# A change to a kernel

A Trainium2 kernel in raw Bass. Each change is traced through the code before it is run; then its result is given, and at the end why.

## The inputs

From the reference program:

~~~python
kernel_name = 'mk_adj_preln_d2_adj_r2_84d26c'
_drawn_inputs = setup_inputs
def setup_inputs(seed: int=0):
    np.random.seed(seed)
    _w = jnp.asarray
    def _rec_inputs():
        import jax
        import jax.numpy as jnp
        _gk = jax.random.key(seed)
        x = -0.0005207 + 1.001 * jax.random.normal(jax.random.fold_in(_gk, 1), (4096, 128), jnp.float32)
        _a = jax.random.bernoulli(jax.random.fold_in(_gk, 2), 0.00195312, (4096, 4096))
        _a = jnp.logical_or(_a, jnp.swapaxes(_a, -1, -2))
        _a = jnp.logical_or(_a, jnp.eye(4096, dtype=bool))
        adj = _a.astype(jnp.int32)
        return (x, adj)
    x, adj = _rec_inputs()
    def _L0_gnn_setup():
        import math
        import jax, jax.numpy as jnp
        import numpy as np
        N = 4096
        F_IN = 128
        F_OUT = 128
        key = jax.random.key(seed)
        ks = jax.random.split(key, 9)
        s = 1.0 / math.sqrt(F_IN)
        return {'x': jax.random.normal(ks[0], (N, F_IN), dtype=jnp.float32), 'adj': jax.random.randint(ks[1], (N, N), 0, 2, dtype=jnp.int32), 'Wq': jax.random.uniform(ks[2], (F_OUT, F_IN), jnp.float32, -s, s), 'bq': jax.random.uniform(ks[3], (F_OUT,), jnp.float32, -s, s), 'Wk': jax.random.uniform(ks[4], (F_OUT, F_IN), jnp.float32, -s, s), 'bk': jax.random.uniform(ks[5], (F_OUT,), jnp.float32, -s, s), 'Wv': jax.random.uniform(ks[6], (F_OUT, F_IN), jnp.float32, -s, s), 'bv': jax.random.uniform(ks[7], (F_OUT,), jnp.float32, -s, s)}
    _L0_gnn_all = _L0_gnn_setup()
    _L0_gnn_in = {k: v for k, v in _L0_gnn_all.items() if k in ('Wq', 'bq', 'Wk', 'bk', 'Wv', 'bv')}
    del _L0_gnn_all
    def _L1_gnn_setup():
        import jax, jax.numpy as jnp
        import numpy as np
        NEG_INF = -9000000000000000.0
        key = jax.random.key(seed)
        k1, k2, k3, k4 = jax.random.split(key, 4)
        N, F = (4096, 128)
        node = jax.random.normal(k1, (N, F), dtype=jnp.float32)
        adj = jax.random.randint(k2, (N, N), 0, 2, dtype=jnp.int32)
        W = jax.random.normal(k3, (F, F), dtype=jnp.float32) * (1.0 / np.sqrt(F))
        a = jax.random.normal(k4, (2 * F, 1), dtype=jnp.float32) * (1.0 / np.sqrt(F))
        return {'node': node, 'adj': adj, 'W': W, 'a': a}
    _L1_gnn_all = _L1_gnn_setup()
    _L1_gnn_in = {k: v for k, v in _L1_gnn_all.items() if k in ('W', 'a')}
    del _L1_gnn_all
    return {'x': x, 'adj': adj, 'L0_gnn_Wq': _L0_gnn_in['Wq'], 'L0_gnn_bq': _L0_gnn_in['bq'], 'L0_gnn_Wk': _L0_gnn_in['Wk'], 'L0_gnn_bk': _L0_gnn_in['bk'], 'L0_gnn_Wv': _L0_gnn_in['Wv'], 'L0_gnn_bv': _L0_gnn_in['bv'], 'L1_gnn_W': _L1_gnn_in['W'], 'L1_gnn_a': _L1_gnn_in['a']}
def setup_inputs(seed=0):
    import zlib
    import numpy as np
    out = dict(_drawn_inputs(seed))
    spreads = {}
    factors = {'L0_gnn_Wq': 5.81, 'L0_gnn_bq': 8.0, 'L0_gnn_Wk': 5.347, 'L0_gnn_bk': 8.0}
    for name, (base, spread) in spreads.items():
        noise = np.random.default_rng([zlib.crc32(name.encode()), seed]).standard_normal(out[name].shape)
        drawn = base * np.exp(spread * noise) if base else spread * noise
        out[name] = jnp.asarray(drawn.astype(out[name].dtype))
    for name, factor in factors.items():
        out[name] = (out[name] * factor).astype(out[name].dtype)
    return out
~~~

## The kernel

This version passes the check below. Parts that the changes do not touch are left out, as marked.

~~~python
from contextlib import ExitStack
import concourse.bass as bass
from concourse import mybir
DT = mybir.dt
F32, F32R, BF16, FP8, I32, U32, U16, U8 = DT.float32, DT.float32r, DT.bfloat16, DT.float8e4, DT.int32, DT.uint32, DT.uint16, DT.uint8
ALU = mybir.AluOpType
ACT = mybir.ActivationFunctionType
AX = mybir.AxisListType
N = 4096
D = 128
T = N // D
NC = T // 4
PART = 1024
NP = N // PART
NEG = -9000000000000000.0
LEAK = 0.01
EPS = 1e-5
MAGIC = 1597463007.0
LOWEST = -3.4028235e38
# ... lines 20 to 22 left out
SAFE = 40.0
PIECES = [slice(4 * c, 4 * c + 4) for c in range(NC - 1)] + [slice(T - 4, T - 2), slice(T - 2, T)]
NP2 = len(PIECES)
class Steps:
    def __init__(self, eng, sem, base=0):
        self.eng, self.sem, self.base, self.n = eng, sem, base, 0
# ... lines 29 to 33 left out
    def do(self, ins):
        self.mark(ins)
        self.wait()
# ... lines 37 to 39 left out
def low_half(words):
    return words.bitcast(BF16)[:, 0::2]
def high_half(words):
    return words.bitcast(BF16)[:, 1::2]
def norm_and_project(nc, tag, ident, eps, x_sb, stats, xc, hT, hooks, jobs, job_sems, pp, x_in):
    def sem(name):
        return ctx.enter_context(nc.semaphore(f"{tag}_{name}"))
# ... lines 47 to 49 left out
    with ExitStack() as ctx:
# ... lines 51 to 56 left out
        block = ctx.enter_context(nc.Block())
# ... lines 58 to 61 left out
        def _(sp):
            hook("sync", sp)
        @block.gpsimd
        def _(pool):
            hook("gpsimd", pool)
            def normalise(c):
                pool.wait_ge(inverse_ready, c + 1)
                for t in range(4 * c, 4 * c + 4):
                    last = nc.gpsimd.tensor_scalar(xc[:, t, :], x_sb[:, t, :], shift[:, t:t + 1], rstd[:, t:t + 1],
                                                   ALU.add, ALU.mult)
                last.then_inc(h_ready, 1)
            for c in range(NC):
                normalise(c)
            hook("gpsimd_end", pool)
        @block.scalar
        def _(act):
            hook("scalar", act)
            def roots(c):
                act.wait_ge(var_ready, c + 1)
                cs = slice(4 * c, 4 * c + 4)
                nc.scalar.activation(root[:, cs], moments[:, cs, 1], ACT.Sqrt, bias=eps[:]).then_inc(root_ready, 1)
            def hT_out(c):
                act.wait_ge(transposed, c + 1)
                nc.scalar.activation(hT[:, 512 * c:512 * c + 512], pt[c % 2][:], ACT.Relu).then_inc(hT_ready, 1)
            roots(0)
            roots(1)
            hT_out(0)
            roots(2)
            for c in range(NC):
                if c + 1 < NC:
                    hT_out(c + 1)
                for j, job in enumerate(jobs):
                    n = J * c + j
                    act.wait_ge(product, n + 1)
                    job[1](pp[n % PRODUCTS], c).then_inc(high_out, 1)
                    if j == 0 and c + 3 < NC:
                        roots(c + 3)
                hook("scalar_chunk", act, c)
        @block.vector
        def _(dve):
            steps = Steps(dve, own)
            hook("vector", dve, steps)
            def moments_of(c):
                dve.wait_ge(x_in[c], 16)
                for t in range(4 * c, 4 * c + 4):
                    last = nc.vector.bn_stats(bn[:, t, :], x_sb[:, t, :])
                steps.do(last)
                for t in range(4 * c, 4 * c + 4):
                    last = nc.vector.bn_aggr(moments[:, t, :], bn[:, t, :])
                last.then_inc(var_ready, 1)
            def inverse(c):
                dve.wait_ge(root_ready, c + 1)
                cs = slice(4 * c, 4 * c + 4)
                steps.do(nc.vector.reciprocal(rstd[:, cs], root[:, cs]))
                nc.vector.tensor_scalar(shift[:, cs], moments[:, cs, 0], -1.0, None, ALU.mult).then_inc(inverse_ready, 1)
            for c in range(2):
                moments_of(c)
                inverse(c)
            hook("vector_early", dve, steps)
            moments_of(2)
            inverse(2)
            for c in range(NC):
                if c + 3 < NC:
                    moments_of(c + 3)
                for j, job in enumerate(jobs):
                    n = J * c + j
                    dve.wait_ge(high_out, highs * c + j + 1)
                    job[2](pp[n % PRODUCTS], c).then_inc(product_read, 1)
                    if j == 0 and c + 3 < NC:
                        inverse(c + 3)
                hook("vector_chunk", dve, steps, c)
        @block.tensor
        def _(pe):
            def to_hT(c):
                pe.wait_ge(h_ready, c + 1)
                if c >= 2:
                    pe.wait_ge(hT_ready, c - 1)
                for b in range(4):
                    last = nc.tensor.transpose(pt[c % 2][:, D * b:D * b + D], xc[:, 4 * c + b, :], ident[:])
                last.then_inc(transposed, 1)
            hook("tensor", pe)
            to_hT(0)
            hook("tensor_early", pe)
            for c in range(NC):
                if c + 1 < NC:
                    to_hT(c + 1)
                if c == 0:
                    hook("tensor_first", pe)
                pe.wait_ge(hT_ready, c + 1)
                for j, job in enumerate(jobs):
                    n = J * c + j
                    if n >= PRODUCTS:
                        pe.wait_ge(product_read, n - PRODUCTS + 1)
                    job[0](pp[n % PRODUCTS], c).then_inc(product, 1)
                hook("tensor_chunk", pe, c)
def build(nc, x, adj, wq, bq, wk, bk, wv, bv, w1, a1, out):
# ... lines 158 to 163 left out
    with ExitStack() as whole:
        def sb(ctx, name, shape, dt):
            return ctx.enter_context(nc.sbuf_tensor(name, shape, dt))
        def pb(ctx, name, shape, dt=F32):
            return ctx.enter_context(nc.psum_tensor(name, shape, dt))
        def sem(name):
            return whole.enter_context(nc.semaphore(name))
        ident = sb(whole, "ident", [D, D], F32)
        ones = sb(whole, "ones", [D, D], F32)
        eps = sb(whole, "eps", [D, 1], F32)
        w_next = sb(whole, "w_next", [D, D], F32)
        wa = sb(whole, "wa", [D, 3], F32)
        wa_rep = sb(whole, "wa_rep", [D, D], F32)
        bv_rep = sb(whole, "bv_rep", [D, D], F32)
        x_sb = sb(whole, "x_sb", [D, T, D], F32)
        stats = dict(bn=sb(whole, "bn", [D, T, 6], F32), moments=sb(whole, "moments", [D, T, 2], F32),
                     root=sb(whole, "root", [D, T], F32), rstd=sb(whole, "rstd", [D, T], F32), shift=sb(whole, "shift", [D, T], F32))
        row_max = sb(whole, "row_max", [D, 4, NP], F32)
        neg_max = sb(whole, "neg_max", [D, 4], F32)
# ... lines 183 to 193 left out
        words_in = [sem("words_in_even"), sem("words_in_odd")]
# ... lines 195 to 202 left out
        v_parts = sb(whole, "v_parts", [D, T, 2, D], BF16)
# ... lines 204 to 207 left out
        scores = [sb(whole, f"scores{i}", [D, N], F32) for i in range(2)]
        v1 = [q_parts[:, T * (D + 1) * i:T * (D + 1) * (i + 1)].rearrange("p (t f) -> p t f", f=D + 1) for i in range(2)]
# ... lines 210 to 212 left out
        big = [over_k[0][:], scores[1][:].bitcast(U32), over_k[1][:],
# ... lines 214 to 220 left out
        top = sb(whole, "top", [D, 2], F32)
        top_turned = sb(whole, "top_turned", [2, 1], F32)
        top_diag = sb(whole, "top_diag", [2, 2], F32)
        flag = sb(whole, "flag", [D, 1], I32)
# ... lines 225 to 227 left out
        spare = [pb(whole, f"spare{i}", [D, 512]) for i in range(4)]
# ... lines 229 to 236 left out
        def sign_bytes(par, src, t, strips=slice(0, 4)):
            return nc.scalar.activation(by_key_tile(lower[par], t)[:, strips], strips_of(src, strips), ACT.Sign,
                                        bias=s_col[:, t, 1:2], saturate=False)
# ... lines 240 to 242 left out
        def load_mask(sp, g, b, par):
            dst = upper[par][:, PART * b:PART * b + PART].bitcast(BF16).rearrange("w (c i) -> w c i", i=D)
            sp.dma_start(dst, mask_dram[g, b], transpose=True).then_inc(words_in[par], 16)
# ... lines 246 to 257 left out
        def split_words(pool, c, i):
            halves = chunk(v1[i], c).bitcast(BF16)
            return nc.gpsimd.tensor_tensor(halves[:, :, 0::2], chunk(v1[i], c), halves[:, :, 1::2], ALU.subtract)
        def weigh_words(c, i):
            return nc.vector.scalar_tensor_tensor(out=v1[i][:, 4 * c:4 * c + 4, 0:D], in0=chunk(h_sb, c), scalar=0.0,
                                                  in1=v1[i][:, 4 * c:4 * c + 4, D].unsqueeze(2).to_broadcast([D, 4, D]),
                                                  op0=ALU.max, op1=ALU.mult)
        def hw_add(c):
            return nc.vector.tensor_tensor(chunk(x_sb, c), chunk(x_sb, c), spare[c % 4][:].rearrange("p (t f) -> p t f", f=D), ALU.add)
        with ExitStack() as first:
            ident_half = sb(first, "ident_half", [D, D], BF16)
            mask_bytes = [sb(first, f"mask_bytes{i}", [D, N], U8) for i in range(2)]
            q_strip = [sb(first, f"q_strip{i}", [D, 2, D], F32R) for i in range(2)]
            def half(h):
                return slice(N // 2 * h, N // 2 * h + N // 2)
# ... lines 273 to 278 left out
            with ExitStack() as c1:
# ... lines 280 to 284 left out
                bias = sb(c1, "bias", [D, 3], F32)
# ... lines 286 to 297 left out
                def constants(pool):
                    pool.memset(eps[:], EPS).then_inc(const_ready, 1)
                    pool.memset(ident[:], 0.0).then_inc(const_ready, 1)
# ... lines 301 to 303 left out
                    pool.memset(ones[:], 1.0).then_inc(const_ready, 1)
# ... lines 305 to 402 left out
                norm_and_project(nc, "first", ident, eps, x_sb, stats, xc, hT,
# ... lines 404 to 407 left out
                                 (sem("first_high_out"), product_read), spare, x_in)
# ... lines 409 to 422 left out
            s1_made, s1_out, last_half, last_att = sem("s1_made"), sem("s1_out"), sem("last_half_scaled"), sem("last_att_ready")
            last_parts, last_x = sem("last_elu_parts"), sem("last_x_ready")
            weighed, hw_added = sem("weighed"), sem("hw_added")
# ... lines 426 to 431 stand in the diff
# ... lines 432 to 445 left out
            with ExitStack() as c2:
# ... lines 447 to 454 left out
                att_neg = sb(c2, "att_neg", [D, D], F32)
                att_exp = sb(c2, "att_exp", [D, D], F32)
                ps_s = [pb(c2, f"ps_s{i}", [D, PART]) for i in range(2)]
                ps_t = spare[0:3]
                ps_a = spare[3][:, 0:2 * D].rearrange("p (k f) -> p k f", k=2)
# ... lines 460 to 466 stand in the diff
                    return not isinstance(c, int) or 0 <= 4 * c + b + off < T
                def at(c, b, off):
                    return (c + (b + off) // 4, (b + off) % 4)
                def strip_cols(n):
                    return bass.ds(n * D, D) if not isinstance(n, int) else slice(n * D, n * D + D)
                def all_periods(eng, period):
                    for b in range(4):
                        period(0, b)
                    with eng.Fori(1, NC - 1) as c:
                        for b in range(4):
# ... lines 477 to 484 stand in the diff
# ... lines 485 to 525 left out
                    for b in range(4):
# ... lines 527 to 534 stand in the diff
                            pool.wait_ge(m_stored[b % 2], 16 * (s // 2) if isinstance(s, int) else 32 * c + 16 * (b // 2))
# ... lines 536 to 551 left out
                    def add_halves(s):
# ... lines 553 to 556 left out
                        nc.gpsimd.tensor_tensor(acc_sb[:, 0, :], acc_sb[:, 0, :], acc_sb[:, 1, :], ALU.add).then_inc(halves_added, 1)
                        pool.wait_ge(halves_added, s + 1)
                        nc.gpsimd.tensor_tensor(att[:], acc_sb[:, 0, :], bv_rep[:], ALU.add).then_inc(att_ready, 1)
                    def add_elu(s):
# ... lines 561 to 565 left out
                        nc.gpsimd.tensor_tensor(xs, xs, att_exp[:], ALU.add).then_inc(epi_done, 1)
# ... lines 567 to 617 left out
                    normalise(4)
                    normalise(5)
                    for c in range(NC):
                        pool.wait_ge(weighed, c + 1)
                        split_words(pool, c, 0)
# ... lines 623 to 634 stand in the diff
                        k = EXP_ORDER[i]
                        sc = scores[bn % 2][:, part(k)]
                        nc.scalar.activation(sc, sc, ACT.Exp, bias=neg_max[:, bn:bn + 1],
                                             accum_out=row_sum[:, bn, k:k + 1]).then_inc(exp_done, 1)
                    def copy_pT(s, i):
                        act.wait_ge(t_done, TURNS * s + i + 1)
                        wait(act, pv_done, 8 * (s - 1) + i + 1)
                        nc.scalar.activation(pT_high[i][:], ps_t[i % 3][:], ACT.Copy).then_inc(pT_ready, 1)
                    def copy_hiT(s, u):
# ... lines 644 to 646 left out
                        nc.scalar.activation(hiT[k][:, half_of], ps_t[(2 + u) % 3][:].bitcast(BF16)[:, half_of],
                                             ACT.Copy).then_inc(hiT_ready, 1)
                    def acc_copy(s, b):
# ... lines 650 to 652 left out
                        nc.scalar.activation(acc_sb[:], ps_a, ACT.Copy, scale=inv_by_parity[:, b % 2:b % 2 + 1]).then_inc(acc_out, 1)
                    def elu_exp(s):
                        act.wait_ge(att_ready, s + 1)
                        wait(act, epi_done, s)
                        nc.scalar.activation(att_neg[:], att[:], ACT.Relu, scale=-1.0).then_inc(att_cut, 1)
                        nc.scalar.activation(att_pos[:], att[:], ACT.Relu)
                        act.wait_ge(att_cut, s + 1)
                        nc.scalar.activation(att_exp[:], att_neg[:], ACT.Exp, scale=-1.0).then_inc(att_exp_ready, 1)
                    def copy_q(n, par):
                        if not (isinstance(n, int) and n < 2):
                            act.wait_ge(s_ready, 4 * (n - 2) + 4)
                        nc.scalar.activation(q_strip[par][:, 0, :], q_hi[:, strip_cols(n)], ACT.Copy).then_inc(q_ready, 1)
                        nc.scalar.activation(q_strip[par][:, 1, :], q_lo[:, strip_cols(n)], ACT.Copy).then_inc(q_ready, 1)
# ... lines 666 to 698 left out
                    def s_out_of(p):
# ... lines 700 to 704 left out
                        nc.scalar.activation(s_col[:, tiles, :], s3, ACT.Copy).then_inc(s_out, 1)
                    def early_signs(p):
                        act.wait_ge(s_out, p + 1)
                        act.wait_ge(s1_out, 1)
# ... lines 709 to 716 left out
                    nc.scalar.activation(att_neg[:], att[:], ACT.Relu, scale=-1.0).then_inc(att_cut, 1)
                    nc.scalar.activation(att_pos[:], att[:], ACT.Relu)
                    act.wait_ge(att_cut, T)
                    nc.scalar.activation(att_exp[:], att_neg[:], ACT.Exp, scale=-1.0).then_inc(last_parts, 1)
                    hT_out(2)
                    act.wait_ge(s1_made, 1)
                    nc.scalar.activation(s1_row[:, 0:512], spare[2][:], ACT.Copy).then_inc(s1_out, 1)
# ... lines 724 to 733 left out
                    nc.scalar.activation(s1_row[:, 512:1024], ps_s3[1], ACT.Copy).then_inc(s1_out, 1)
                    for c in range(LOW_VECTOR, LOW_EARLY):
                        for t in range(4 * c, 4 * c + 4):
                            last = nc.scalar.activation(v1[1][:, t, 0:D], h_sb[:, t, :], ACT.Relu, scale=v1[1][:, t, D:D + 1])
# ... lines 738 to 745 stand in the diff
                        dve.wait_ge(s_ready, 4 * n + k + 1)
                        nc.vector.memset(gate[:, NP * bn + k:NP * bn + k + 1], 0.0)
                        nc.vector.tensor_tensor_reduce(
                            out=scores[bn % 2][:, part(k)], in0=ps_s[k % 2][:], in1=mask[bn % 2][:, part(k)], scale=1.0,
                            scalar=LOWEST, op0=ALU.add, op1=ALU.max, accum_out=row_max[:, bn, k:k + 1]).then_inc(masked, 1)
# ... lines 751 to 754 left out
                    def turned_low(s, i):
                        dve.wait_ge(pT_ready, 2 * s + i + 1)
                        nc.vector.tensor_tensor(pT_low[i][:], ps_t[i % 3][:], pT_high[i][:], ALU.subtract).then_inc(pT_low_ready, 1)
                    def low_part(s, b, k):
# ... lines 759 to 761 left out
                        nc.vector.tensor_tensor(low[k][:], p, high_half(p), ALU.subtract).then_inc(low_done, 1)
# ... lines 763 to 773 left out
                    tail = Steps(dve, tail_own)
# ... lines 775 to 806 left out
                    def last_attention():
# ... lines 808 to 817 left out
                        nc.vector.scalar_tensor_tensor(out=att[:], in0=ps_a[:, 0, :], scalar=inv, in1=acc_sb[:, 0, :],
                                                       op0=ALU.mult, op1=ALU.add).then_inc(last_att, 1)
                    def last_elu():
# ... lines 821 to 824 left out
                        nc.vector.tensor_tensor(xs, xs, att_exp[:], ALU.add).then_inc(last_x, 1)
# ... lines 826 to 839 left out
                    def period(c, b):
# ... lines 841 to 844 left out
                        if not has(c, b, -1):
# ... lines 846 to 850 left out
                            find_max(s + 1, bn)
# ... lines 852 to 860 stand in the diff
                        else:
                            low_part(s, b, 1)
                            low_part(s, b, 2)
                            turned_low(s, 0)
# ... lines 865 to 870 left out
                        if isinstance(c, int) and s == T - 3:
                            dve.wait_ge(var_made, 1)
                            first_guess(FIRST)
                            tail.wait()
# ... lines 875 to 903 left out
                    dve.wait_ge(words_in[0], 64)
# ... lines 905 to 914 left out
                    nc.vector.tensor_scalar(hT_diag[:], ident[:], hT_total[:], None, ALU.mult).then_inc(top_ready, 1)
# ... lines 916 to 918 left out
                    tail.do(nc.vector.tensor_reduce(out=top_turned[:], in_=ps_s2[0:2, 0:D], axis=AX.X, op=ALU.max))
                    nc.vector.tensor_scalar(top_diag[:], ident[0:2, 0:2], top_turned[:], None, ALU.mult).then_inc(top_d, 1)
                    dve.wait_ge(scaled_ready, 1)
                    dve.wait_ge(signs_ready, 1)
# ... lines 923 to 933 stand in the diff
                        wait(pe, masked, 4 * n + k - 1)
                        high, rest = q_strip[par][:, 0, :], q_strip[par][:, 1, :]
                        for h in range(2):
                            col = slice(PART * k + 512 * h, PART * k + 512 * h + 512)
# ... lines 938 to 942 left out
                    def turn(s, b, i, times_before):
# ... lines 944 to 946 left out
                        for t in range(4):
                            col = 512 * (6 + i) + D * t
# ... lines 949 to 979 left out
                    def tile_times_v(i, n):
                        j = PV_ORDER[i]
                        t = 4 * j + n
                        first, final = i == 0 and n == 0, i == NC - 1 and n == 3
# ... lines 984 to 1051 left out
                    def hw_product(c):
                        wait(pe, hw_added, c - 3)
                        for b in range(4):
                            last = nc.tensor.matmul(spare[c % 4][:, D * b:D * b + D], hT2[:, 512 * c + D * b:512 * c + D * b + D],
                                                    w_next[:], start=True, stop=True)
                        last.then_inc(hw_made, 1)
# ... lines 1058 to 1065 left out
                    for p in range(2, NP2 - 1):
# ... lines 1067 to 1069 left out
                        if 2 <= p < 6:
                            if p == 4:
                                pe.wait_ge(s1_out, 1)
# ... lines 1073 to 1090 stand in the diff
            sums_out, epi2, stored = sem("sums_out"), sem("result_ready"), [sem("even_results_stored"), sem("odd_results_stored")]
            own2 = sem("second_vector_steps")
            g_adj, g_mask, g_max, g_exp, g_split = (sem(f"g_{n}") for n in ("adj_in", "mask_ready", "max", "exp", "split"))
            g_t, g_pT, g_pv, g_acc, g_out, g_stored = (
# ... lines 1095 to 1101 stand in the diff
                z_top = sb(c4, "z_top", [D, T], F32)
# ... lines 1103 to 1108 left out
                recip = sb(c4, "recip", [D, 1], F32)
# ... lines 1110 to 1122 stand in the diff
                block = c4.enter_context(nc.Block())
                F_STEPS = 6
                G_STEPS = 5
                def last_of(s):
                    return isinstance(s, int) and s == T - 1
# ... lines 1128 to 1133 stand in the diff
                    with eng.If(way == 0):
# ... lines 1135 to 1140 stand in the diff
                            sp.dma_start(out_tiles[g, b // 2, b % 2], res[b % 2][:]).then_inc(stored[b % 2], 16)
                        def body(g, par, more=True):
                            for b in range(4):
                                store(g, b)
                                if more:
                                    load_mask(sp, g + 2, b, par)
                        for i, cs in enumerate(S1_CHUNKS):
                            sp.wait_ge(s1_stored[i], 16 * (cs.stop - cs.start))
                            row = s1_dram[cs.start:cs.stop].rearrange("c t p -> (c t p)")
                            sp.dma_start(s1_row[:, 512 * cs.start:512 * cs.stop], row.partition_broadcast(D)).then_inc(s1_in[i], 16)
                        body(0, 0)
                        body(1, 1)
                        with sp.Fori(1, NC // 2 - 1) as h:
                            body(2 * h, 0)
                            body(2 * h + 1, 1)
                        body(NC - 2, 0, False)
                        body(NC - 1, 1, False)
# ... lines 1158 to 1163 stand in the diff
                            s = 4 * c + b
                            wait(sp, g_mask, s)
                            sp.dma_start(adj_g, adj_tiles[c, b // 2, b % 2]).then_inc(g_adj, 16)
                            sp.wait_ge(g_out, s + 1)
                            sp.dma_start(out_tiles[c, b // 2, b % 2], res[0][:]).then_inc(g_stored, 16)
                        for b in range(4):
                            strip(0, b)
                        with sp.Fori(1, NC) as c:
                            for b in range(4):
                                strip(c, b)
                        sp.wait_ge(g_stored, 16 * T)
# ... lines 1175 to 1180 stand in the diff
                            split_words(pool, c, 1).then_inc(low_split, 1)
# ... lines 1182 to 1187 stand in the diff
                            hw_add(c)
                    def fast(dve):
                        steps = Steps(dve, own2)
                        s1 = s_col[:, :, 0]
# ... lines 1192 to 1195 left out
                        nc.vector.scalar_tensor_tensor(out=ac[:, 1, :], in0=s1, scalar=LEAK, in1=z_top[:],
                                                       op0=ALU.mult, op1=ALU.subtract).then_inc(prep_exp, 1)
                        first_steps = steps.n
                        for c in range(LOW_EARLY, NC):
                            weigh_words(c, 1).then_inc(weighed2, 1)
                        def cut(g, par, b):
                            s = 4 * g + b
                            if b == 0:
                                dve.wait_ge(words_in[par], 64 * (g // 2 + 1) if isinstance(g, int) else 32 * g + (64 if par == 0 else 32))
# ... lines 1205 to 1210 left out
                            if isinstance(g, int) and g == 1 and b == 0:
                                dve.wait_ge(vector_second, 1)
# ... lines 1213 to 1268 left out
                    def general(dve):
# ... lines 1270 to 1273 left out
                        for c in range(NC + 1):
                            if c < NC:
                                wait(dve, g_spread, c - 1)
                                for b in range(4):
                                    last = nc.vector.tensor_scalar(pT_g[c % 2][:, D * b:D * b + D], ident[:],
                                                                   s_col[:, 4 * c + b, 1:2], None, ALU.mult)
# ... lines 1280 to 1286 stand in the diff
                            steps = Steps(dve, g_own, G_STEPS * s)
                            dve.wait_ge(g_adj, 16 * s + 16)
                            src = adj_g.rearrange("p (g w k) -> p g k w", w=D, k=2)
                            nc.vector.tensor_scalar(mask_g.rearrange("p (g k w) -> p g k w", w=D, k=2), src,
# ... lines 1291 to 1311 stand in the diff
                            steps.do(nc.vector.tensor_tensor(numer[:], acc_g[:, 0], acc_g[:, 1], ALU.add))
                            nc.vector.scalar_tensor_tensor(out=res[0][:], in0=numer[:], scalar=inv_sum[:, 1:2], in1=tile_of(x_sb, s),
                                                           op0=ALU.mult, op1=ALU.add).then_inc(g_out, 1)
# ... lines 1315 to 1317 left out
                            strip(s)
# ... lines 1319 to 1324 stand in the diff
                        act.wait_ge(ac_ready, 1)
# ... lines 1326 to 1336 left out
                        def body(g, par, more=True):
                            if more:
# ... lines 1339 to 1343 left out
                                nc.scalar.activation(s1_block[:], s1_row[:, src], ACT.Copy).then_inc(row_copied, 1)
# ... lines 1345 to 1363 left out
                    def general(act):
# ... lines 1365 to 1398 stand in the diff
                                        last.then_inc(upper_done, 1)
# ... lines 1400 to 1406 left out
                        body(NC - 1, 1)
# ... lines 1408 to 1414 stand in the diff
                            wait(pe, g_acc, s)
                            for j in range(NC + 1):
                                if j < NC:
# ... lines 1418 to 1432 stand in the diff
                        with pe.Fori(1, T) as s:
# ... lines 1434 to 1449 left out
~~~

## The check

Each version is built for the chip and then run in the instruction-level simulator with its race detector on. The run must end, and the outputs must be finite and agree with the reference within bounds. A version can fail by a data race, a semaphore race, a deadlock, NaN or inf, wrong values, a read of memory that it has not written, or a refusal by the build. The simulator fills memory that was never written with NaN and refuses most reads of bytes that still belong to an earlier tile.

## Change 1, to the kernel above

~~~diff
--- before.py
+++ after.py
@@ -426,6 +426,7 @@
             top_ready, top_t, top_d, top_b = sem("top_ready"), sem("top_turned"), sem("top_diag_ready"), sem("top_spread")
             var_made, seed_made, pool_tail = sem("variances_made"), sem("seeds_made"), sem("tail_pool_steps")
             low_weighed, low_by_scalar = sem("low_weighed"), sem("low_weighed_by_scalar")
+            low_split, flag_ready = sem("low_split"), sem("flag_ready")
             EARLY = slice(0, 2)
             FIRST, MIDDLE, LAST = slice(0, 24), slice(24, 30), slice(30, 32)
             LOW_EARLY = 6
@@ -460,7 +461,6 @@
                 turned_x = [ps_s[0][:, 512 * i:512 * i + 512] for i in range(2)]
                 ps_s3 = [ps_s[1][:, 512 * i:512 * i + 512] for i in range(2)]
                 ps_s2 = ps_s3[0]
-                block = c2.enter_context(nc.Block())
                 def part(k):
                     return slice(PART * k, PART * k + PART)
                 def has(c, b, off):
@@ -477,8 +477,7 @@
                             period(c, b)
                     for b in range(4):
                         period(NC - 1, b)
-                @block.sync
-                def _(sp):
+                def first_layer_sync(sp):
                     def load(c, b, h):
                         sp.wait_ge(bytes_ready, 2 * (4 * c + b - 1) + h + 1)
                         sp.dma_start(adj_sb[h], adj_halves[c, b // 2, b % 2, h]).then_inc(adj_in[h], 16)
@@ -527,8 +526,7 @@
                         load_mask(sp, 1, b, 1)
                     for i, cs in enumerate(S1_CHUNKS):
                         store_s1(cs, i)
-                @block.gpsimd
-                def _(pool):
+                def first_layer_gpsimd(pool):
                     def make_bytes(c, b):
                         s = 4 * c + b
                         if not (isinstance(s, int) and s < 2):
@@ -623,12 +621,11 @@
                         if c == NC - 2:
                             for n in range(LOW_VECTOR):
                                 pool.wait_ge(low_weighed, n + 1)
-                                split_words(pool, n, 1)
+                                split_words(pool, n, 1).then_inc(low_split, 1)
                     for c in range(LOW_VECTOR, LOW_EARLY):
                         pool.wait_ge(low_by_scalar, c - LOW_VECTOR + 1)
-                        split_words(pool, c, 1)
-                @block.scalar
-                def _(act):
+                        split_words(pool, c, 1).then_inc(low_split, 1)
+                def first_layer_scalar(act):
                     def exps(n, bn, i):
                         if i == 0:
                             act.wait_ge(max_ready, n + 1)
@@ -738,8 +735,7 @@
                         last.then_inc(low_by_scalar, 1)
                     for t in range(LATE_EARLY):
                         sign_bytes(0, s1_row, t, LATE)
-                @block.vector
-                def _(dve):
+                def first_layer_vector(dve):
                     def add_mask(n, bn, k):
                         dve.wait_ge(mask_ready, 2 * n + k // 2 + 1)
                         wait(dve, t_done, TURNS * (n - 2) + (3, 4, 6, 2)[k])
@@ -852,9 +848,9 @@
                             low_part(s, b, 2)
                         elif ahead:
                             turned_low(s, 0)
-                            turned_low(s, 1)
                             low_part(s, b, 1)
                             add_mask(s + 1, bn, 2)
+                            turned_low(s, 1)
                             low_part(s, b, 2)
                             add_mask(s + 1, bn, 3)
                             find_max(s + 1, bn)
@@ -923,11 +919,10 @@
                     cut_lower(0, 0).then_inc(lower_ready, 1)
                     dve.wait_ge(top_b, 1)
                     tail.do(nc.vector.tensor_copy(top[:], ps_s2[:, 0:2]))
-                    tail.do(nc.vector.tensor_scalar(flag[:], top[:, 1:2], SAFE, None, ALU.is_le))
+                    nc.vector.tensor_scalar(flag[:], top[:, 1:2], SAFE, None, ALU.is_le).then_inc(flag_ready, 1)
                     dve.wait_ge(lower_ready, 1)
                     cut_upper(0, 0).then_inc(parts_ready, 1)
-                @block.tensor
-                def _(pe):
+                def first_layer_tensor(pe):
                     def make_scores(n, par, k):
                         if k == 0:
                             pe.wait_ge(q_ready, 2 * n + 2)
@@ -1073,18 +1068,23 @@
                             hw_product(p - 2)
                         if p + 2 < NP2:
                             turn_h(p + 2)
+                    def unused_products(n):
+                        for _ in range(n):
+                            nc.tensor.matmul(turned_x[0][:, 0:2 * D], ident_half[:], v_parts[:, 0, :, :], start=True, stop=True)
                     s_products(NP2 - 1)
                     pe.wait_ge(s_out, NP2 - 1)
                     s1_product(1, ps_s3[1])
                     hw_product(4)
+                    hw_product(5)
+                    unused_products(12)
                     pe.wait_ge(top_ready, 1)
                     nc.tensor.transpose(ps_s2[0:2, 0:D], top[:], ident[:])
                     nc.tensor.matmul(ps_s2[:, D:2 * D], ones[:], hT_diag[:], start=True, stop=True).then_inc(top_t, 1)
-                    hw_product(5)
+                    hw_product(6)
                     pe.wait_ge(top_d, 1)
                     nc.tensor.matmul(ps_s2[:, 0:2], ones[0:2, :], top_diag[:], start=True, stop=True).then_inc(top_b, 1)
-                    for c in range(6, NC):
-                        hw_product(c)
+                    hw_product(7)
+                    unused_products(16)
         if True:
             prep_exp, ac_ready = sem("prep_exponents"), sem("ac_ready")
             row_copied, strip_done, upper_done = sem("row_copied"), sem("strip_summed"), sem("last_upper_summed")
@@ -1095,7 +1095,7 @@
                 sem(f"g_{n}") for n in ("transposed", "pT_ready", "pv_done", "acc_out", "out_ready", "stored"))
             g_own, g_high, g_diag, g_spread = sem("g_vector_steps"), sem("g_h_high"), sem("g_s2_diag"), sem("g_s2_spread")
             g_s2 = sem("g_s2_row_ready")
-            weighed2, low_split, vector_second = sem("low_weighed_by_vector"), sem("low_split"), sem("second_vector_signs")
+            weighed2, vector_second = sem("low_weighed_by_vector"), sem("second_vector_signs")
             with ExitStack() as c4:
                 ac = sb(c4, "ac", [D, 2, T], F32)
                 scalar_gate = sb(c4, "scalar_gate", [D, 2], F32)
@@ -1110,13 +1110,13 @@
                 numer = sb(c4, "numer", [D, D], F32)
                 res = [sb(c4, f"res{i}", [D, D], F32) for i in range(2)]
                 ps_x = [[pb(c4, f"ps_x{i}{k}", [D, D + 1, 2]) for k in range(2)] for i in range(2)]
-                ps_t = spare[0:2]
-                ps_a = spare[2][:, 0:2 * D].rearrange("p (k f) -> p k f", k=2)
+                ps_g = spare[0:2]
+                ps_ga = spare[2][:, 0:2 * D].rearrange("p (k f) -> p k f", k=2)
                 pT_g = [sb(c4, f"g_pT{i}", [D, 512], F32) for i in range(2)]
                 VECTOR_SECOND = 12
                 s2_row = s1_row
                 acc_g = sums[0][:, 0].rearrange("p f k -> p (f k)")[:, 0:2 * D].rearrange("p (k f) -> p k f", k=2)
-                scores = big[0].bitcast(F32)
+                scores_g = big[0].bitcast(F32)
                 adj_g = big[1].bitcast(I32)
                 mask_g = big[2][:, 0:N // 2].bitcast(BF16)
                 h_parts = big[3].bitcast(BF16).rearrange("p (t k f) -> p t k f", k=2, f=D)
@@ -1128,6 +1128,7 @@
                 def tile_of(m, s):
                     return m[:, s, :] if isinstance(s, int) else m[:, bass.ds(s, 1), :].rearrange("p o f -> p (o f)")
                 def choose(eng, fast, general):
+                    eng.wait_ge(flag_ready, 1)
                     way = eng.value_load(flag[0:1, 0:1], min_val=0, max_val=1)
                     with eng.If(way == 1):
                         fast(eng)
@@ -1135,6 +1136,7 @@
                         general(eng)
                 @block.sync
                 def _(sp):
+                    first_layer_sync(sp)
                     def fast(sp):
                         def store(g, b):
                             sp.wait_ge(epi2, 4 * g + b + 1)
@@ -1158,6 +1160,8 @@
                         for b in range(2):
                             sp.wait_ge(stored[b], 16 * T // 2)
                     def general(sp):
+                        for words in words_in:
+                            sp.wait_ge(words, 64)
                         for i, cs in enumerate(S1_CHUNKS):
                             sp.wait_ge(s1_stored[i], 16 * (cs.stop - cs.start))
                         def strip(c, b):
@@ -1175,6 +1179,7 @@
                     choose(sp, fast, general)
                 @block.gpsimd
                 def _(pool):
+                    first_layer_gpsimd(pool)
                     def fast(pool):
                         for n, c in enumerate(range(LOW_EARLY, NC)):
                             pool.wait_ge(weighed2, n + 1)
@@ -1182,6 +1187,7 @@
                     choose(pool, fast, lambda pool: None)
                 @block.vector
                 def _(dve):
+                    first_layer_vector(dve)
                     def add_last_hw(dve):
                         for c in range(4, NC):
                             dve.wait_ge(hw_made, c + 1)
@@ -1280,7 +1286,7 @@
                                 last.then_inc(g_diag, 1)
                             if c >= 1:
                                 dve.wait_ge(g_spread, c)
-                                last = nc.vector.tensor_copy(s2_row[:, 512 * c - 512:512 * c], ps_t[(c - 1) % 2][:])
+                                last = nc.vector.tensor_copy(s2_row[:, 512 * c - 512:512 * c], ps_g[(c - 1) % 2][:])
                         last.then_inc(g_s2, 1)
                         dve.wait_ge(g_s2, 1)
                         def strip(s):
@@ -1291,21 +1297,21 @@
                                                     0.0, NEG, ALU.is_le, ALU.mult).then_inc(g_mask, 1)
                             wait(dve, g_t, 8 * s)
                             s1 = s_col[:, s, 0:1] if isinstance(s, int) else s_col[:, bass.ds(s, 1), 0]
-                            steps.do(nc.vector.tensor_scalar(scores, s2_row[:], s1, None, ALU.add))
-                            steps.do(nc.vector.scalar_tensor_tensor(out=scores, in0=scores, scalar=LEAK, in1=scores,
+                            steps.do(nc.vector.tensor_scalar(scores_g, s2_row[:], s1, None, ALU.add))
+                            steps.do(nc.vector.scalar_tensor_tensor(out=scores_g, in0=scores_g, scalar=LEAK, in1=scores_g,
                                                                     op0=ALU.mult, op1=ALU.max))
                             dve.wait_ge(g_mask, s + 1)
                             nc.vector.memset(gate[:, 0:1], 0.0)
                             for k in range(NP):
                                 part = slice(PART * k, PART * k + PART)
                                 ins = nc.vector.tensor_tensor_reduce(
-                                    out=scores[:, part], in0=scores[:, part], in1=mask_g[:, part], scale=1.0, scalar=LOWEST,
+                                    out=scores_g[:, part], in0=scores_g[:, part], in1=mask_g[:, part], scale=1.0, scalar=LOWEST,
                                     op0=ALU.add, op1=ALU.max, accum_out=row_max[:, 0, k:k + 1])
                             steps.do(ins)
                             nc.vector.tensor_reduce(out=neg_max[:, 0:1], in_=row_max[:, 0, :], axis=AX.X, op=ALU.max,
                                                     negate=True).then_inc(g_max, 1)
                             dve.wait_ge(g_exp, s + 1)
-                            nc.vector.tensor_tensor(low_half(scores), scores, high_half(scores), ALU.subtract).then_inc(g_split, 1)
+                            nc.vector.tensor_tensor(low_half(scores_g), scores_g, high_half(scores_g), ALU.subtract).then_inc(g_split, 1)
                             steps.do(nc.vector.reciprocal(inv_sum[:, 1:2], row_sum[:, 0, 0:1]))
                             dve.wait_ge(g_acc, s + 1)
                             wait(dve, g_stored, 16 * s)
@@ -1319,6 +1325,7 @@
                     choose(dve, fast, general)
                 @block.scalar
                 def _(act):
+                    first_layer_scalar(act)
                     def fast(act):
                         act.wait_ge(prep_exp, 1)
                         nc.scalar.activation(ac[:], ac[:], ACT.Exp).then_inc(ac_ready, 1)
@@ -1365,34 +1372,37 @@
                         nc.scalar.activation(h_parts[:, :, 0, :], h_sb[:], ACT.Relu).then_inc(g_high, 1)
                         def strip(s):
                             act.wait_ge(g_max, s + 1)
-                            nc.scalar.activation(scores, scores, ACT.Exp, bias=neg_max[:, 0:1],
+                            nc.scalar.activation(scores_g, scores_g, ACT.Exp, bias=neg_max[:, 0:1],
                                                  accum_out=row_sum[:, 0, 0:1]).then_inc(g_exp, 1)
                             for j in range(NC):
                                 act.wait_ge(g_t, 8 * s + j + 1)
                                 wait(act, g_pv, 8 * s + j - 1)
-                                nc.scalar.activation(pT_g[j % 2][:], ps_t[j % 2][:], ACT.Copy).then_inc(g_pT, 1)
+                                nc.scalar.activation(pT_g[j % 2][:], ps_g[j % 2][:], ACT.Copy).then_inc(g_pT, 1)
                             act.wait_ge(g_pv, 8 * s + 8)
                             wait(act, g_out, s)
-                            nc.scalar.activation(acc_g, ps_a, ACT.Copy).then_inc(g_acc, 1)
+                            nc.scalar.activation(acc_g, ps_ga, ACT.Copy).then_inc(g_acc, 1)
                         strip(0)
                         with act.Fori(1, T) as s:
                             strip(s)
                     choose(act, fast, general)
                 @block.tensor
                 def _(pe):
+                    first_layer_tensor(pe)
                     def fast(pe):
                         def body(g, par):
                             for b in range(4):
                                 s = 4 * g + b
                                 pe.wait_ge(parts_ready, s + 1)
                                 wait(pe, sums_out, s - 1)
+                                if isinstance(s, int) and s == 1:
+                                    pe.wait_ge(s1_out, 2)
                                 if not isinstance(s, int):
-                                    nc.tensor.matmul(ps_t[0][:, 0:1], v1[0][:, 0, 0:D // 2].bitcast(BF16), v1[0][:, 0, 0:1].bitcast(BF16)[:, 0:1],
+                                    nc.tensor.matmul(ps_g[0][:, 0:1], v1[0][:, 0, 0:D // 2].bitcast(BF16), v1[0][:, 0, 0:1].bitcast(BF16)[:, 0:1],
                                                      start=True, stop=True)
                                 for k, m in enumerate((upper[par], lower[par])):
                                     for t in range(T):
-                                        if isinstance(s, int) and s == 0 and k == 1 and t % 4 == 0 and t // 4 >= LOW_EARLY:
-                                            pe.wait_ge(low_split, t // 4 - LOW_EARLY + 1)
+                                        if isinstance(s, int) and s == 0 and k == 1 and t % 4 == 0:
+                                            pe.wait_ge(low_split, t // 4 + 1)
                                         last = nc.tensor.matmul(ps_x[b % 2][k][:], by_key_tile(m, t)[:, b], v1[k][:, t, :].bitcast(BF16),
                                                                 start=(t == 0), stop=(t == T - 1))
                                     if k == 0 and last_of(s):
@@ -1408,7 +1418,7 @@
                     def general(pe):
                         for c in range(NC):
                             pe.wait_ge(g_diag, c + 1)
-                            nc.tensor.matmul(ps_t[c % 2][:], ones[:], pT_g[c % 2][:], start=True, stop=True).then_inc(g_spread, 1)
+                            nc.tensor.matmul(ps_g[c % 2][:], ones[:], pT_g[c % 2][:], start=True, stop=True).then_inc(g_spread, 1)
                         pe.wait_ge(g_s2, 1)
                         def strip(s):
                             pe.wait_ge(g_split, s + 1)
@@ -1418,15 +1428,15 @@
                                     wait(pe, g_pT, 8 * s + j - 1)
                                     for i in range(4):
                                         col = 512 * j + D * i
-                                        last = nc.tensor.transpose(ps_t[j % 2][:, D * i:D * i + D], scores[:, col:col + D], ident[:])
+                                        last = nc.tensor.transpose(ps_g[j % 2][:, D * i:D * i + D], scores_g[:, col:col + D], ident[:])
                                     last.then_inc(g_t, 1)
                                 if j >= 1:
                                     pe.wait_ge(g_pT, 8 * s + j)
                                     for i in range(4):
                                         words = pT_g[(j - 1) % 2][:, D * i:D * i + D]
                                         t = 4 * (j - 1) + i
-                                        nc.tensor.matmul(ps_a, high_half(words), h_parts[:, t, :, :], start=(t == 0), stop=False)
-                                        last = nc.tensor.matmul(ps_a[:, 0, :], low_half(words), h_parts[:, t, 0, :], start=False,
+                                        nc.tensor.matmul(ps_ga, high_half(words), h_parts[:, t, :, :], start=(t == 0), stop=False)
+                                        last = nc.tensor.matmul(ps_ga[:, 0, :], low_half(words), h_parts[:, t, 0, :], start=False,
                                                                 stop=(t == T - 1))
                                     last.then_inc(g_pv, 1)
                         strip(0)
~~~

### Trace

Step 1, the hunks in order.
- 426: `low_split` and `flag_ready` become semaphores made before c2.
- 460: the `nc.Block()` of c2 is removed.
- 477, 527, 623, 738, 923: the five engine bodies become functions `first_layer_*`. Both printed `split_words(pool, ..., 1)` calls gain `.then_inc(low_split, 1)`.
- 852: `turned_low(s, 1)` moves behind `add_mask(s + 1, bn, 2)`.
- 923 (flag): `tail.do(...)` becomes a plain instruction with an increment of `flag_ready`.
- 1073: `unused_products` is added, writing `turned_x[0][:, 0:256]`, and the `hw_product` calls are reordered.
- 1095 to 1115: `low_split` leaves the later list; `ps_t`, `ps_a`, `scores` become `ps_g`, `ps_ga`, `scores_g`.
- 1128 onward: `choose` waits for `flag_ready`; each engine calls its first-layer function before `choose`; the general sync path waits for `words_in`.
- 1365 onward: PE fast waits `s1_out` 2 at s = 1, and `low_split` `t // 4 + 1` for every chunk at s = 0, k = 1. The rest are renames.

Step 2, names. The first-layer functions are now called after the c4 names are bound, so a closure over a rebound name would read the new object. `copy_hiT` reads `ps_t[(2 + u) % 3]`, which needs three entries; c4 would have bound two, and the rename to `ps_g` prevents that. `scores[bn % 2]` needs the list, and `scores_g` prevents the clash. `part` inside the general strip is assigned inside that function, so it stays local. The left-out lines may hold other names; no printed one clashes.

Step 3, the flag. `choose` reads `flag[0:1, 0:1]` after `eng.wait_ge(flag_ready, 1)`, and the only printed increment rides on the `tensor_scalar` that writes `flag`. Its input `top` comes from `tail.do(nc.vector.tensor_copy(top[:], ...))`, which waits. Vector itself also waits in `choose`. This closes at the new wait line.

Step 4, `low_split` values. Pool increments LOW_VECTOR times in the c == 6 trip, then once for each chunk from LOW_VECTOR to LOW_EARLY - 1, making 6. Pool fast adds chunks 6 and 7, making 8. PE waits 1 at t = 0, 4 at t = 12, 8 at t = 28. Chunk order equals increment order, so chunk c is covered by c + 1. The `v1[1]` reads at k = 1 are covered by that wait.

Step 5, what the removed block ordered for `v1[0]`. The end of the c2 block separated the first layer's compute on every engine from the c4 block. Pool's printed lines are:
`for c in range(NC):`
`pool.wait_ge(weighed, c + 1)`
`split_words(pool, c, 0)`
and the next line is the diff's `if c == NC - 2:`. There is no `then_inc` on the split of half 0. `split_words` writes `halves[:, :, 0::2]`, that is, the low bf16 of every word in chunk c of `v1[0]`.

Step 6, the reader. In PE fast, s = 0, the waits are `parts_ready` 1 and `wait(pe, sums_out, s - 1)`; the s == 1 wait does not apply. Then k = 0 with t = 0..31 issues `nc.tensor.matmul(ps_x[0][0][:], ..., v1[0][:, t, :].bitcast(BF16), ...)`. The moving operand covers both halves of all 129 words, the low ones included. The new wait is guarded by `k == 1`, so none of the 32 matmuls of k = 0 stands behind it.

Step 7, can another chain order it? `parts_ready` and `flag_ready` are incremented by Vector. An order from Pool needs a Pool increment at or after the half-0 split. After `normalise(5)` the printed Pool stream contains only half-0 splits without increments and half-1 splits incrementing `low_split`. The sole printed waiter on `low_split` is the k = 1 line, and the name was not available to the first layer before this change. Vector's `scaled_ready` and `signs_ready` waits have left-out producers, but a Pool producer would have to sit before line 618, ahead of the splits.

Take c = 7. Vector increments `weighed` to 8, Pool may still be in the c = 6 trip doing LOW_VECTOR half-1 splits, and then does split(7, 0). Vector meanwhile proceeds to `cut_upper(0, 0).then_inc(parts_ready, 1)` with no Pool wait shown. PE may therefore read t = 28..31 of `v1[0]` while Pool writes. Chunks 0 to 6 lack an edge as well. The Trainium skill's overview page says engines run in parallel and synchronise only through semaphores, so elapsed time gives no order.

Step 8, could left-out lines of PE fast hold a wait before `body(0, 0)`? Lines 1400 to 1406 stand between the `upper_done` increment and `body(NC - 1, 1)`. They must carry the `sums_out` increment and the earlier body calls. A wait there on a Pool semaphore would have had no increment to rely on except `low_split`, which the diff would show as a moved use. A `low_split` wait before the first body would also make the k = 1 guard pointless. The unordered pair stands.

Step 9, reuse of c2 memory. `ps_s` (four banks) is released when c2 closes, and `ps_x` may take those banks. `ps_x[1]` against the scalar read of `ps_s3[1]` is covered by `pe.wait_ge(s1_out, 2)`. If `ps_x[0]` falls on `ps_s[0]`, the earlier PE writes are on the same queue, and some readers are left out. In SBUF, c4 tiles such as `ac` and `res` may fall on `att_neg` and `att_exp`. Vector's `last_elu` reads `att_exp` earlier on the queue that writes `ac`; addresses are not shown, so this stays open.

Step 10, `unused_products`. Operands are bf16 `ident_half` and `v_parts[:, 0, :, :]`, 256 columns into a 512-column bank: legal for PE. Whether readers of `turned_x[0]` have finished before the first 12 depends on left-out waits. `hw_product(7)` waits `hw_added` 4, and `hw_product(6)` waits 3. `add_last_hw` starts at chunk 4, so chunks 0 to 3 are added earlier on Vector and no printed cycle arises, although `top_d` stands between them.

Step 11, the moved `turned_low(s, 1)`. `add_mask` with k = 2 waits `t_done` `TURNS * (s - 1) + 6`, a count of the previous strip. It also waits `s_ready` for k = 2; the PE order in that period is left out, so a cycle cannot be shown. The operands do not change.

Step 12, weighing. The firmest finding is the `v1[0]` pair: Pool's half-0 splits have no increment, and the PE k = 0 matmuls have no wait that leads to them, on every schedule, now that the block boundary is gone. If the timing is unlucky the values could differ too, but the race detector should report the unordered pair first. The memory reuse of step 9 would be the same class. Forecast: a data race.

Verdict before the run: it fails with a data race (chance of passing: 8 in 100).

### Result

The version read memory that it had not written, or went out of bounds.

~~~text
RuntimeError: Attempt to read data for sbuf tensor ident_half (id: 48) accessed memory that's potentially conflicting with
  - ac (line 166, 
~~~

## Trying a fix

The message is cut after `ac (line 166, `; that line is the one inside `sb` and names no reader. It says `ident_half` was read where the bytes also belong to `ac`. `ident_half` belongs to `first`; `ac` is the first tile of c4 and takes its place. The late printed reader is the added `unused_products(16)`. Vector raises `flag_ready` after `top_b`, then may write `ac` in `fast`; PE still has `hw_product(7)` and these 16 matmuls. The first 12 precede `top_b`. The repair needs operands that outlive `first`: `ident` and `ones`, in `whole`, as bf16, still 256 columns. A wait before `ac` would hold up the second layer. The same loss of the block boundary left the pair of steps 5 to 7, so Pool's half-0 splits now increment and PE waits.

~~~diff
--- before.py
+++ after.py
@@ -428,4 +428,5 @@
             low_weighed, low_by_scalar = sem("low_weighed"), sem("low_weighed_by_scalar")
             low_split, flag_ready = sem("low_split"), sem("flag_ready")
+            words_split = sem("words_split")
             EARLY = slice(0, 2)
             FIRST, MIDDLE, LAST = slice(0, 24), slice(24, 30), slice(30, 32)
@@ -618,5 +619,5 @@
                     for c in range(NC):
                         pool.wait_ge(weighed, c + 1)
-                        split_words(pool, c, 0)
+                        split_words(pool, c, 0).then_inc(words_split, 1)
                         if c == NC - 2:
                             for n in range(LOW_VECTOR):
@@ -1071,5 +1072,5 @@
                     def unused_products(n):
                         for _ in range(n):
-                            nc.tensor.matmul(turned_x[0][:, 0:2 * D], ident_half[:], v_parts[:, 0, :, :], start=True, stop=True)
+                            nc.tensor.matmul(turned_x[0][:, 0:2 * D], high_half(ident[:]), ones[:].bitcast(BF16), start=True, stop=True)
                     s_products(NP2 - 1)
                     pe.wait_ge(s_out, NP2 - 1)
@@ -1402,6 +1403,6 @@
                                 for k, m in enumerate((upper[par], lower[par])):
                                     for t in range(T):
-                                        if isinstance(s, int) and s == 0 and k == 1 and t % 4 == 0:
-                                            pe.wait_ge(low_split, t // 4 + 1)
+                                        if isinstance(s, int) and s == 0 and t % 4 == 0:
+                                            pe.wait_ge((words_split, low_split)[k], t // 4 + 1)
                                         last = nc.tensor.matmul(ps_x[b % 2][k][:], by_key_tile(m, t)[:, b], v1[k][:, t, :].bitcast(BF16),
                                                                 start=(t == 0), stop=(t == T - 1))
~~~

`ident` and `ones` keep their bytes through c4 and nothing printed rewrites them after the constants, so the late matmuls no longer touch `ac`. The half-0 splits give eight increments in chunk order and PE waits for 1 to 8; Pool needs nothing from the second layer for them, so no cycle should arise. The remaining risk is another tile of c2 or `first`, for example `hT2` if it lies there, read by `hw_product(7)` after `flag_ready`. Chance of passing: 70 in 100.

The patched version passed the check.

The run confirms that the late read of `ident_half` is gone; the patched version was not run on a chip. The patch cures it and keeps the filler products with other operands. The `v1[0]` hunk gives up PE's start ahead of Pool's half-0 splits, chunk by chunk; no run tested it alone. That a wait before `ac` "would hold up the second layer" was not tested.

## Why change 1 failed

The deciding rule is the one that the message applies: most reads of bytes that another tile has written since are refused. In the kernel before the change, the c2 block ended before any c4 tile was written, and these products did not exist.

On a chip this read would only spoil products in `turned_x[0]` that no printed line reads, so this fault alone likely troubles only the checker (not run).

The trace in hindsight. Step 10 went wrong: "Operands are bf16 `ident_half` and `v_parts[:, 0, :, :]`, 256 columns into a 512-column bank: legal for PE." It checked dtype and width, and assumed the operand was still allocated. The printed `sb(first, ...)`, and `if True:` at the indentation of `with ExitStack() as first:`, show that it was not. Step 9 raised `ac` falling on older tiles, but named only c2's `att_neg` and `att_exp`, never the tiles of `first`.

Step 12's claim that the detector should report the `v1[0]` pair first was not met. Its remark that memory reuse "would be the same class" was also false: the run refused a memory conflict between two tiles and reported no data race.

The pair itself stands in the printed lines of the failing version, though no run reported it: the filler products come earlier on PE than the `k = 0` matmuls, and the run stopped there. The patched version orders each chunk of `v1[0]` at s = 0 through `words_split`. Step 8's argument that a hidden wait would make the guard pointless was inference, not proof, so the pair, and the `v1[0]` hunk with it, rests on the left-out lines 1400 to 1406 holding no such wait. Step 8's statement that these lines "must carry the `sums_out` increment" is unsupported too: PE itself waits for `sums_out` before it writes a `ps_x` pair again, which points to the engine that reads the sums, and no printed line shows the increment.

To carry over. When engine code moves past the close of an allocation stack, list every tile it reads or writes, added filler instructions included, and check which stack owns each and whether the first write of any later tile on the same bytes is ordered after that access.
